# Slot schedule of the attention and expert pipeline rearranged, with the row-max split moved from GpSimd to the Vector engine

A Trainium2 kernel in raw Bass, reviewed for correctness before it was run.

## The reference

~~~python
import numpy as np
import jax
import jax.numpy as jnp
def _softmax(x, axis=-1):
    return jax.nn.softmax(x, axis=axis)
def _gelu(x):
    return jax.nn.gelu(x, approximate=True)
def _silu(x):
    return jax.nn.silu(x)
def _sigmoid(x):
    return jax.nn.sigmoid(x)
def _layernorm(x, axis=-1, eps=1e-05):
    m = jnp.mean(x, axis=axis, keepdims=True)
    v = jnp.var(x, axis=axis, keepdims=True)
    return (x - m) / jnp.sqrt(v + eps)
def _scatter_add(tgt, idx, src, axis=0):
    return tgt.at[idx].add(src)
def _segment_sum(src, seg, n):
    return jax.ops.segment_sum(src, seg, n)
kernel_name = 'mk_adaln_d1_jaxref_r8_37b329'
def setup_inputs(seed: int=0):
    np.random.seed(seed)
    _w = jnp.asarray
    def _L0_attn_setup():
        import jax, jax.numpy as jnp
        import numpy as np
        import math
        H = 16
        N_EMBD = 128
        EPS = 1e-05
        key = jax.random.key(seed)
        ks = jax.random.split(key, 6)
        B, T, C = (2, 256, 128)
        x = jax.random.normal(ks[0], (B, T, C), dtype=jnp.float32)
        s = 0.02
        Wq = jax.random.normal(ks[1], (C, N_EMBD), dtype=jnp.float32) * s
        Wk = jax.random.normal(ks[2], (C, N_EMBD), dtype=jnp.float32) * s
        Wv = jax.random.normal(ks[3], (C, N_EMBD), dtype=jnp.float32) * s
        Wo = jax.random.normal(ks[4], (N_EMBD, C), dtype=jnp.float32) * s
        return {'x': x, 'Wq': Wq, 'bq': jnp.zeros((N_EMBD,), jnp.float32), 'Wk': Wk, 'bk': jnp.zeros((N_EMBD,), jnp.float32), 'Wv': Wv, 'bv': jnp.zeros((N_EMBD,), jnp.float32), 'Wo': Wo, 'bo': jnp.zeros((C,), jnp.float32), 'gamma': jnp.ones((C,), jnp.float32), 'beta': jnp.zeros((C,), jnp.float32)}
    _L0_attn_in = _L0_attn_setup()
    def _L0_ffn_setup():
        import jax, jax.numpy as jnp
        import numpy as np
        TOP_K = 2
        NUM_EXPERTS = 8
        key = jax.random.key(seed)
        ks = jax.random.split(key, 8)
        h, d, ds, E = (128, 64, 128, NUM_EXPERTS)
        s = 1.0 / np.sqrt(h)
        return {'x': jax.random.normal(ks[0], (2, 256, h), jnp.float32), 'router': jax.random.normal(ks[1], (h, E), jnp.float32) * s, 'experts_gate': jax.random.normal(ks[2], (E, h, d), jnp.float32) * s, 'experts_up': jax.random.normal(ks[3], (E, h, d), jnp.float32) * s, 'experts_down': jax.random.normal(ks[4], (E, d, h), jnp.float32) * (1.0 / np.sqrt(d)), 'shared_gate': jax.random.normal(ks[5], (h, ds), jnp.float32) * s, 'shared_up': jax.random.normal(ks[6], (h, ds), jnp.float32) * s, 'shared_down': jax.random.normal(ks[7], (ds, h), jnp.float32) * (1.0 / np.sqrt(ds))}
    _L0_ffn_in = _L0_ffn_setup()
    _L0_c = _w((lambda *s: np.random.randn(*s).astype(np.float32) * 0.05)(8, 128))
    _L0_wmod = _w((lambda *s: np.random.randn(*s).astype(np.float32) * 0.05)(128, 6 * 128) * 128 ** (-0.5))
    _d = {'L0_attn_x': _L0_attn_in['x'], 'L0_attn_Wq': _L0_attn_in['Wq'], 'L0_attn_bq': _L0_attn_in['bq'], 'L0_attn_Wk': _L0_attn_in['Wk'], 'L0_attn_bk': _L0_attn_in['bk'], 'L0_attn_Wv': _L0_attn_in['Wv'], 'L0_attn_bv': _L0_attn_in['bv'], 'L0_attn_Wo': _L0_attn_in['Wo'], 'L0_attn_bo': _L0_attn_in['bo'], 'L0_attn_gamma': _L0_attn_in['gamma'], 'L0_attn_beta': _L0_attn_in['beta'], 'L0_ffn_router': _L0_ffn_in['router'], 'L0_ffn_experts_gate': _L0_ffn_in['experts_gate'], 'L0_ffn_experts_up': _L0_ffn_in['experts_up'], 'L0_ffn_experts_down': _L0_ffn_in['experts_down'], 'L0_ffn_shared_gate': _L0_ffn_in['shared_gate'], 'L0_ffn_shared_up': _L0_ffn_in['shared_up'], 'L0_ffn_shared_down': _L0_ffn_in['shared_down'], 'L0_c': _L0_c, 'L0_wmod': _L0_wmod}
    _x0 = _d['L0_attn_x']
    _d['L0_attn_x'] = jax.random.normal(jax.random.fold_in(jax.random.key(seed), 1), (8, 512, 128), dtype=_x0.dtype)
    del _x0
    return _d
def reference(L0_attn_x, L0_attn_Wq, L0_attn_bq, L0_attn_Wk, L0_attn_bk, L0_attn_Wv, L0_attn_bv, L0_attn_Wo, L0_attn_bo, L0_attn_gamma, L0_attn_beta, L0_ffn_router, L0_ffn_experts_gate, L0_ffn_experts_up, L0_ffn_experts_down, L0_ffn_shared_gate, L0_ffn_shared_up, L0_ffn_shared_down, L0_c, L0_wmod):
    def _L0_attn_ref(x, Wq, bq, Wk, bk, Wv, bv, Wo, bo, gamma, beta):
        import jax, jax.numpy as jnp
        import numpy as np
        import math
        H = 16
        N_EMBD = 128
        EPS = 1e-05
        B, T, _ = x.shape
        Dh = N_EMBD // H
        def split_heads(y):
            return y.reshape(B, T, H, Dh).transpose(0, 2, 1, 3)
        q = split_heads(x @ Wq + bq)
        k = split_heads(x @ Wk + bk)
        v = split_heads(x @ Wv + bv)
        att = jnp.einsum('bhtd,bhsd->bhts', q, k) * (1.0 / math.sqrt(Dh))
        causal = jnp.tril(jnp.ones((T, T), dtype=bool))
        att = jnp.where(causal[None, None], att, -jnp.inf)
        att = jax.nn.softmax(att, axis=-1)
        o = jnp.einsum('bhts,bhsd->bhtd', att, v)
        o = o.transpose(0, 2, 1, 3).reshape(B, T, N_EMBD)
        y = o @ Wo + bo
        mu = jnp.mean(y, axis=-1, keepdims=True)
        var = jnp.var(y, axis=-1, keepdims=True)
        return (y - mu) * jax.lax.rsqrt(var + EPS) * gamma + beta
    def _L0_ffn_ref(x, router, experts_gate, experts_up, experts_down, shared_gate, shared_up, shared_down):
        import jax, jax.numpy as jnp
        import numpy as np
        TOP_K = 2
        NUM_EXPERTS = 8
        b, s, h = x.shape
        E = router.shape[1]
        shared_act = jax.nn.silu(jnp.einsum('bsh,hd->bsd', x, shared_gate))
        shared_up_out = jnp.einsum('bsh,hd->bsd', x, shared_up)
        shared_out = jnp.einsum('bsd,dh->bsh', shared_act * shared_up_out, shared_down)
        router_probs = jax.nn.softmax(jnp.einsum('bsh,he->bse', x, router), axis=-1)
        topk_probs, topk_idx = jax.lax.top_k(router_probs, TOP_K)
        coef = jnp.sum(jax.nn.one_hot(topk_idx, E, dtype=x.dtype) * topk_probs[..., None], axis=2)
        coef = coef.reshape(b * s, E)
        x_flat = x.reshape(b * s, h)
        gate = jnp.einsum('th,ehd->etd', x_flat, experts_gate)
        up = jnp.einsum('th,ehd->etd', x_flat, experts_up)
        expert_out = jnp.einsum('etd,edh->eth', jax.nn.silu(gate) * up, experts_down)
        routed = jnp.einsum('eth,te->th', expert_out, coef)
        return routed.reshape(b, s, h) + shared_out
    x = L0_attn_x
    mod = (_silu(L0_c) @ L0_wmod).reshape(L0_c.shape[0], 6, 1, -1)
    sa, ca, ga, sb, cb, gb = (mod[:, 0], mod[:, 1], mod[:, 2], mod[:, 3], mod[:, 4], mod[:, 5])
    ga = (2 * (ga >= 0) - 1) * jnp.maximum(jnp.abs(ga), 0.25)
    gb = (2 * (gb >= 0) - 1) * jnp.maximum(jnp.abs(gb), 0.25)
    h = _layernorm(x, axis=-1) * (1 + ca) + sa
    x = x + ga * _L0_attn_ref(h, L0_attn_Wq, L0_attn_bq, L0_attn_Wk, L0_attn_bk, L0_attn_Wv, L0_attn_bv, L0_attn_Wo, L0_attn_bo, L0_attn_gamma, L0_attn_beta)
    h = _layernorm(x, axis=-1) * (1 + cb) + sb
    x = x + gb * _L0_ffn_ref(h, L0_ffn_router, L0_ffn_experts_gate, L0_ffn_experts_up, L0_ffn_experts_down, L0_ffn_shared_gate, L0_ffn_shared_up, L0_ffn_shared_down)
    return x
_drawn_inputs = setup_inputs
def setup_inputs(seed=0):
    import zlib
    import numpy as np
    out = dict(_drawn_inputs(seed))
    spreads = {'L0_attn_bq': (0.0, 0.8),
     'L0_attn_bk': (0.0, 0.8),
     'L0_attn_bv': (0.0, 0.1),
     'L0_attn_bo': (0.0, 0.1),
     'L0_attn_gamma': (1.0, 0.2),
     'L0_attn_beta': (0.0, 0.359)}
    factors = {'L0_attn_Wq': 8.0, 'L0_attn_Wk': 8.0, 'L0_attn_Wv': 3.871}
    for name, (base, spread) in spreads.items():
        noise = np.random.default_rng([zlib.crc32(name.encode()), seed]).standard_normal(out[name].shape)
        drawn = base * np.exp(spread * noise) if base else spread * noise
        out[name] = jnp.asarray(drawn.astype(out[name].dtype))
    for name, factor in factors.items():
        out[name] = (out[name] * factor).astype(out[name].dtype)
    return out
~~~

## The kernel before

This version passed the check below.

Parts that the change does not touch are left out, as marked.

~~~python
from contextlib import ExitStack
import numpy as np
import concourse.bass as bass
from concourse import mybir
F32 = mybir.dt.float32
BF16 = mybir.dt.bfloat16
ALU = mybir.AluOpType
ACT = mybir.ActivationFunctionType
AX_X = mybir.AxisListType.X
P = 128
B = 8
T = 512
TT = T // P
C = 128
H = 16
DH = C // H
GH = 4
G = H // GH
NG = B * G
PARTS = 3
KROWS = PARTS * PARTS * DH
MROWS = KROWS + PARTS
SROWS = PARTS * DH
E = 8
DE = 64
FB = E * DE // P
MB = FB + 1
VC = 32
EPS = 1e-5
SCALE = DH ** -0.5
MASKED = -3.0e38
S1_UNITS = ([(h, 1, 3) for h in range(GH)] + [(h, 1, 2) for h in range(GH)]
            + [(0, 2, 1), (2, 2, 1)] + [(0, 4, 0)])
S2_UNITS = ([[(h, 0)] for h in range(GH)] + [[(h, 1), (h, 3)] for h in range(GH)]
            + [[(0, 2), (1, 2)], [(2, 2), (3, 2)]])
U1, U2 = len(S1_UNITS), len(S2_UNITS)
P_AT = {0: 0, 1: 512, 3: 896, 2: 1024}
P_LEN = 1280
PV_ORDER = [(0, 4), (1, 8), (3, 8), (2, 10)]
EXTRA = {
    0: {0: [("xres", "prev"), ("xin", "next")], 1: [("o", "")], 5: [("xs", "next")],
        8: [("xn", "next")], 11: [("xt", "next")], 12: [("q", "next")], 14: [("k", "next")]},
    1: {0: [("o", "")], 1: [("vaug", "cur")], 2: [("ot", "prev")], 4: [("y", "prev")],
        6: [("yn", "prev")], 7: [("v", "next"), ("stack", "next")], 9: [("x2", "prev")],
        12: [("x2n", "prev")], 14: [("x2t", "prev")]},
    2: {0: [("lg", "prev"), ("route", "prev")], 2: [("o", ""), ("g0", "prev")], 3: [("u0", "prev"), ("prob", "prev")],
        4: [("g1", "prev")], 5: [("above", "prev")], 6: [("u1", "prev")], 7: [("rank", "prev")], 8: [("g2", "prev")],
        9: [("ct", "prev")], 10: [("u2", "prev")], 11: [("c0", "prev")], 13: [("c1", "prev")], 14: [("c2", "prev")]},
    3: {1: [("o", "")], 2: [("g3", "prev")], 4: [("u3", "prev")], 5: [("c3", "prev")],
        6: [("g4", "prev")], 8: [("u4", "prev")], 11: [("down0", "prev")], 12: [("down1", "prev")],
        13: [("down2", "prev")], 14: [("down3", "prev"), ("fin", "prev")]},
}
S2_LAG = 5
def slots(has_prev, has_cur, has_next):
    live = {"prev": has_prev, "cur": has_cur, "next": has_next}
    out = []
    for s in range(G):
        s1 = has_cur
        s2 = has_cur and (s > 0 or has_prev) or (has_prev and s == 0)
        o = (has_prev and s < 2) or (has_cur and s >= 2)
        for k in range(U2 + S2_LAG):
            if s1 and k == 0:
                out.append((s, "load", 0))
            if s1 and k < U1:
                out.append((s, "s1", k))
            if s2 and k >= S2_LAG:
                out.append((s, "s2", k - S2_LAG))
            for name, whose in EXTRA[s].get(k, []):
                if (name == "o" and o) or (name != "o" and live[whose]):
                    out.append((s, name, 0) if name[-1] not in "01234" or name == "x2"
                               else (s, name[:-1], int(name[-1])))
        if s2:
            out += [(s, "pv", 0), (s, "pv", 1)]
        if s1:
            out.append((s, "max", 0))
        if s2:
            out += [(s, "pv", 2), (s, "pv", 3), (s, "uev", 0)]
    return out
PROLOGUE = [(0, t, 0) for t in ("xin", "xs", "cond", "xn", "xt", "q", "k", "stack", "v", "gates")]
KINDS = {-1: PROLOGUE, 0: slots(False, True, True), 1: slots(True, True, True),
         7: slots(True, True, False), 8: slots(True, False, False)}
LOOP = (1, 7)
MISC_TASKS = ("o", "ot", "y", "x2t", "lg", "ct", "c", "xt", "q", "k", "v", "max")
def misc_uses(kind):
    return [x for x in KINDS[kind] if x[1] in MISC_TASKS]
def misc_at(it, task):
    before = len(misc_uses(-1))
    if isinstance(it, int) and it <= 0:
        return (before if it == 0 else 0) + misc_uses(it).index(task)
    before += len(misc_uses(0))
    each = len(misc_uses(1))
    if isinstance(it, int) and it >= LOOP[1]:
        before += (LOOP[1] - 1) * each + (len(misc_uses(7)) if it == 8 else 0)
        return before + misc_uses(it).index(task)
    return it * each + (before - each + misc_uses(1).index(task))
def need(eng, sem, value):
    if not isinstance(value, int) or value > 0:
        eng.wait_ge(sem, value)
def need_all(eng, const, *waits):
    waits = [(m, v if isinstance(v, int) else eng.to_reg(v)) for m, v in waits]
    eng.wait_ge(*const)
    for m, v in waits:
        need(eng, m, v)
def walk(eng, run):
    for it in (-1, 0):
        for s, name, a in KINDS[it]:
            run(it, s, name, a)
    with eng.Fori(*LOOP) as it:
        for s, name, a in KINDS[1]:
            run(it, s, name, a)
    for it in (7, 8):
        for s, name, a in KINDS[it]:
            run(it, s, name, a)
def block_kernel(nc, x, Wq, bq, Wk, bk, Wv, bv, Wo, bo, gamma, beta, router, w_gate, w_up, w_down,
                 sh_gate, sh_up, sh_down, cond, wmod, out):
    q_scr = nc.dram_tensor("q_scr", [P, PARTS, T], BF16, kind="Internal").ap()
    k_scr = [nc.dram_tensor(f"k_scr{r}", [P, PARTS, T], BF16, kind="Internal").ap()
             for r in range(PARTS)]
    with ExitStack() as ctx:
        def sb(name, shape, dt=F32):
            return ctx.enter_context(nc.sbuf_tensor(name, shape, dt))
        def bank(name):
            return ctx.enter_context(nc.psum_tensor(name, [P, 512], F32))
        def sem(name):
            return ctx.enter_context(nc.semaphore(name))
        s1_bank = [bank("s1_bank0"), bank("s1_bank1")]
# ... lines 127 to 186 left out
        const_done = sem("const_done")
        minus_ones = sem("minus_ones")
        ct_step = sem("ct_step")
        cond_mm = sem("cond_mm")
        gates_read = sem("gates_read")
        vec_setup = sem("vec_setup")
        x_in_ready, x_stats, x_mv = sem("x_in_ready"), sem("x_stats"), sem("x_mv")
        x_ve, x_rstd, x_norm = sem("x_ve"), sem("x_rstd"), sem("x_norm")
        q_first, k_first = sem("q_first"), sem("k_first")
        q_second, k_second, q_split, k_split = (sem(x) for x in ("q_second", "k_second", "q_split", "k_split"))
        scr_written = sem("scr_written")
        misc_written, misc_read = sem("misc_written"), sem("misc_read")
        stacked = [sem(f"stacked{g}") for g in range(G)]
        s1_written, s1_reduced = sem("s1_written"), sem("s1_reduced")
        s2_written, exp_done, probs_ready = sem("s2_written"), sem("exp_done"), sem("probs_ready")
        max_step, max_split, max_landed = sem("max_step"), sem("max_split"), sem("max_landed")
        pv_done, u_ready, denom_ready, v_ready = (sem(x) for x in ("pv_done", "u_ready", "denom_ready", "v_ready"))
        xres_in, xres_ready = sem("xres_in"), sem("xres_ready")
        y_stats, y_mv, y_ve, y_rstd = (sem(x) for x in ("y_stats", "y_mv", "y_ve", "y_rstd"))
        x2_stats, x2_mv, x2_ve, x2_rstd, x2_norm = (
            sem(x) for x in ("x2_stats", "x2_mv", "x2_ve", "x2_rstd", "x2_norm"))
        y_norm, y_scaled, x2_ready = sem("y_norm"), sem("y_scaled"), sem("x2_ready")
        lmax_ready, logit_ready, expo_ready = sem("lmax_ready"), sem("logit_ready"), sem("expo_ready")
        route_step, coef_ready, coef_step, coef_split = (
            sem(x) for x in ("route_step", "coef_ready", "coef_step", "coef_split"))
        weighted = sem("weighted")
        gate_written, tanh_ready, gate_read = sem("gate_written"), sem("tanh_ready"), sem("gate_read")
        up_written, up_read = sem("up_written"), sem("up_read")
        down_written, ffn_gated, out_ready, stored = (
            sem(x) for x in ("down_written", "ffn_gated", "out_ready", "stored"))
        block = ctx.enter_context(nc.Block())
        QKV_DMAS, ROW_DMAS, FFN_DMAS = 5, 4, 11
        Q_DMAS = 2 * PARTS
        SCR_DMAS = 1 + 1 + 2 * (PARTS - 1)
        GATE_USES = MB + 1
        ROUTE_STEPS = 8
# ... lines 223 to 227 left out
        def _(sp):
# ... lines 229 to 235 left out
            def load_stacks(it, g):
# ... lines 237 to 239 left out
                for r in range(PARTS):
                    rows = slice(SROWS * r, SROWS * (r + 1))
                    for stack, scr in ((q_stack, q_scr), (k_stack, k_scr[r])):
                        src = scr.rearrange("(h d) s t -> (d s) h t", d=DH)
                        sp.dma_start(stack[rows, heads, :], src[:, heads, :]).then_inc(stacked[g], 16)
            def run(it, s, name, a):
                if name == "xin" and not (isinstance(it, int) and it == -1):
# ... lines 247 to 251 left out
                if name == "stack":
                    sp.wait_ge(const_done, 1)
                    for g in range(G):
                        need(sp, stacked[g], it * (16 * Q_DMAS) + 16 * Q_DMAS)
# ... lines 256 to 278 left out
        def _(pool):
# ... lines 280 to 306 left out
            def inv_std(key, mv_sem, ve_sem, rstd_sem, b1):
                need_all(pool, (const_done, 1), (mv_sem, b1))
                nc.gpsimd.tensor_scalar(var_eps[key][:, :], mean_var[key][:, :, 1], EPS, None, ALU.add).then_inc(ve_sem, 1)
                pool.wait_ge(ve_sem, b1)
                nc.gpsimd.tensor_tensor(rstd[key][:, :], var_eps[key][:, :], neg_half[:, :], ALU.pow).then_inc(rstd_sem, 1)
            def split_rest(it, name, parts, rest, second, done):
                need_all(pool, (const_done, 1), (misc_read, misc_at(it, name) + 1), (scr_written, it * (16 * SCR_DMAS) + 16 * SCR_DMAS))
                nc.gpsimd.tensor_scalar(parts[:, 1, :], rest[:, :], 1.0, None, ALU.mult).then_inc(second, 1)
                pool.wait_ge(second, it + 2)
                nc.gpsimd.tensor_tensor(parts[:, 2, :], rest[:, :], parts[:, 1, :], ALU.subtract).then_inc(done, 1)
            def run(it, s, name, a):
                if name == "xs":
# ... lines 319 to 327 left out
                if name == "vaug":
                    need(pool, pv_done, it * G)
                    pool.wait_ge(misc_read, misc_at(it, misc_uses(it if isinstance(it, int) else 1)[0]))
                    pool.wait_ge(rows_in, 16 * ROW_DMAS)
                    nc.gpsimd.tensor_tensor(
                        v_aug[:, :, :, 0:DH], v_tok[:, :, :].rearrange("p t (h d) -> p t h d", h=H),
                        bv_row[:, :].rearrange("p (h d) -> p h d", h=H).unsqueeze(1).to_broadcast([P, TT, H, DH]),
                        ALU.add).then_inc(v_ready, 1)
                if name == "yn":
                    pool.wait_ge(y_norm, it)
                    nc.gpsimd.tensor_tensor(y_sb[:, :, :], y_sb[:, :, :], over_tiles(gamma_a[:, it - 1, :]),
                                            ALU.mult).then_inc(y_scaled, 1)
                if name == "c":
                    pool.wait_ge(misc_read, misc_at(it, (s, "c", a)) + 1)
                    pool.wait_ge(up_read, it * MB + (a + 1 - MB))
                    nc.gpsimd.tensor_tensor(hidden[:, a, :], hidden[:, a, :], coef_sb[:, :], ALU.mult).then_inc(weighted, 1)
                if name == "fin":
                    pool.wait_ge(gate_read, it * GATE_USES)
                    need(pool, stored, it * 16 - 16)
                    nc.gpsimd.tensor_tensor(out_sb[:, :, :], ffn_sb[:, :, :], x2[:, :, :], ALU.add).then_inc(out_ready, 1)
                if name == "q":
                    split_rest(it, (s, "q", 0), q_parts, q_rest, q_second, q_split)
# ... lines 350 to 352 left out
                    ng = (s - 1) % G
                    pr = probs[ng % 2]
                    need_all(pool, (const_done, 1), (exp_done, it * (G * U2) + U2 * (s - 1) + a + 1))
                    h, j = S2_UNITS[a][0]
                    if a < 4:
                        view, pat = pr[:, h, P_AT[0]:P_AT[0] + P], [[1, P]]
                    elif a < 8:
                        at = P_AT[1]
                        step = P_AT[3] - P_AT[1]
                        view = pr[:, h, at:at + 2 * step].rearrange("p (a b) -> p a b", a=2)[:, :, 0:P]
                        pat = [[0, 2], [1, P]]
                    else:
                        view, pat = pr[:, h:h + 2, P_AT[2]:P_AT[2] + P], [[0, 2], [1, P]]
                    nc.gpsimd.affine_select(out=view, in_=view, compare_op=ALU.is_ge, fill=0.0, base=0,
                                            pattern=pat, channel_multiplier=-1).then_inc(probs_ready, 1)
                if name == "max":
                    rm = row_max[s % 2][:, :, :].rearrange("p h t -> p (h t)")
                    n4, c4 = it * (G * 3), 3 * s
                    need_all(pool, (const_done, 1), (s1_reduced, it * (G * U1) + U1 * (s + 1)), (misc_written, misc_prev_max(it, s)))
                    nc.gpsimd.tensor_scalar(max_parts[:, 0, :], rm, 1.0, None, ALU.mult).then_inc(max_step, 1)
                    pool.wait_ge(max_step, n4 + (c4 + 1))
                    nc.gpsimd.tensor_tensor(max_rest[:, :], rm, max_parts[:, 0, :], ALU.subtract).then_inc(max_step, 1)
                    need_all(pool, (const_done, 1), (max_step, n4 + (c4 + 2)))
                    nc.gpsimd.tensor_scalar(max_parts[:, 1, :], max_rest[:, :], 1.0, None, ALU.mult).then_inc(max_step, 1)
                    pool.wait_ge(max_step, n4 + (c4 + 3))
                    nc.gpsimd.tensor_tensor(max_parts[:, 2, :], max_rest[:, :], max_parts[:, 1, :],
                                            ALU.subtract).then_inc(max_split, 1)
                if name == "y":
                    inv_std("y", y_mv, y_ve, y_rstd, it)
                if name == "x2":
                    inv_std("x2", x2_mv, x2_ve, x2_rstd, it)
                if name == "ot":
                    pool.wait_ge(xres_in, it * 16)
                    pool.wait_ge(vec_setup, 1)
                    nc.gpsimd.tensor_tensor(x_res[:, :, :], x_res[:, :, :], over_tiles(beta_a[:, it - 1, :]),
                                            ALU.add).then_inc(xres_ready, 1)
                if name == "rank":
                    c = coef[:, :, :]
                    cp = [coef_parts[:, :, E * k:E * k + E] for k in range(PARTS)]
                    need_all(pool, (const_done, 1), (coef_ready, it))
                    nc.gpsimd.tensor_scalar(cp[0], c, 1.0, None, ALU.mult).then_inc(coef_step, 1)
                    pool.wait_ge(coef_step, it * 3 - 2)
                    nc.gpsimd.tensor_tensor(coef_rest[:, :, :], c, cp[0], ALU.subtract).then_inc(coef_step, 1)
                    need_all(pool, (const_done, 1), (coef_step, it * 3 - 1))
                    nc.gpsimd.tensor_scalar(cp[1], coef_rest[:, :, :], 1.0, None, ALU.mult).then_inc(coef_step, 1)
                    pool.wait_ge(coef_step, it * 3)
                    nc.gpsimd.tensor_tensor(cp[2], coef_rest[:, :, :], cp[1], ALU.subtract).then_inc(coef_split, 1)
            def misc_prev_max(it, s):
                if s > 0:
                    return misc_at(it, (s - 1, "max", 0)) + 1
                if isinstance(it, int) and it == 0:
                    return 0
                last = misc_at(it, misc_uses(1)[0] if not isinstance(it, int) else misc_uses(it)[0])
                return last
            walk(pool, run)
        @block.scalar
        def _(act):
            act.wait_ge(cond_in, 32)
            nc.scalar.activation(cond_t[:, :], cond_sb[:, :], ACT.Tanh, scale=0.5).then_inc(ct_step, 1)
            for dst, src in ((bv_row, bv), (gamma_row, gamma), (beta_row, beta), (bo_row, bo)):
                act.dma_start(dst[:, :], src.unsqueeze(0).to_broadcast([P, C])).then_inc(rows_in, 16)
            act.dma_start(wo[:, :], Wo).then_inc(ffn_in, 16)
            act.wait_ge(const_done, 1)
            act.dma_start(w_router[:, 0:E], router).then_inc(ffn_in, 16)
            for dst, experts, shared in ((wg, w_gate, sh_gate), (wu, w_up, sh_up)):
                act.dma_start(dst[:, 0:FB * P].rearrange("p (e d) -> p e d", e=E),
                              experts.rearrange("e h d -> h e d")).then_inc(ffn_in, 16)
                act.dma_start(dst[:, FB * P:MB * P], shared).then_inc(ffn_in, 16)
            for m in range(FB):
# ... lines 422 to 425 left out
            def part_first(it, name, col, parts, first):
                act.wait_ge(misc_written, misc_at(it, name) + 1)
                need(act, scr_written, it * (16 * SCR_DMAS) + 16 * SCR_DMAS)
                nc.scalar.activation(parts[:, 0, :], misc[:, :], ACT.Identity, bias=col[:, 0:1]).then_inc(first, 1)
            def run(it, s, name, a):
                if name == "xt":
                    act.wait_ge(misc_written, misc_at(it, (s, "xt", 0)) + 1)
                    nc.scalar.activation(h1T[:, :], misc[:, :], ACT.Identity, scale=mod_cols[:, 1, it + 1].unsqueeze(1),
                                         bias=mod_cols[:, 0, it + 1].unsqueeze(1)).then_inc(misc_read, 1)
                if name == "q":
                    part_first(it, (s, "q", 0), bq_col, q_parts, q_first)
                if name == "k":
                    part_first(it, (s, "k", 0), bk_col, k_parts, k_first)
                if name == "v":
                    act.wait_ge(misc_written, misc_at(it, (s, "v", 0)) + 1)
                    need(act, v_ready, it + 1)
                    nc.scalar.activation(v_tok[:, :, :], misc_tok, ACT.Copy).then_inc(misc_read, 1)
                if name == "s2":
                    pr = probs[(s - 1) % G % 2]
                    u = U2 * (s - 1) + a
                    act.wait_ge(s2_written, it * (G * U2) + (u + 1))
                    h, j = S2_UNITS[a][0]
                    src = s2_bank[u % 2][:, :]
# ... lines 449 to 455 left out
                if name == "uev":
                    act.wait_ge(pv_done, it * G + s)
                    if not (isinstance(it, int) and (it, s) in ((0, 1),)):
                        act.wait_ge(misc_written, misc_at(it, (s, "o", 0)) + 1)
                    nc.scalar.activation(u_sb[:, :], pv_bank[:, :], ACT.Copy).then_inc(u_ready, 1)
                if name == "max":
                    k = misc_at(it, (s, "max", 0)) + 1
                    act.wait_ge(misc_written, k)
                    need(act, max_landed, it * (16 * G) + 16 * s)
                    nc.scalar.activation(max_rows[:, :], misc_bf[0:PARTS * GH * TT, 0:P], ACT.Copy).then_inc(misc_read, 1)
                    act.wait_ge(misc_read, k)
                    act.dma_start(q_stack[KROWS:MROWS, GH * s:GH * s + GH, :].rearrange("p h (b t) -> p (h b) t", t=P),
# ... lines 468 to 492 left out
        def _(dve):
# ... lines 494 to 507 left out
            def gates():
# ... lines 509 to 514 left out
                for i, gate in enumerate((gate_a, gate_b)):
                    dve.wait_ge(gates_read, i + 1)
                    dve.wait_ge(ct_step, 6 + 4 * i)
                    nc.vector.tensor_scalar(gate_sign[:, :, :], gate[:, :, :], 0.0, 2.0, ALU.is_ge, ALU.mult).then_inc(ct_step, 1)
                    dve.wait_ge(ct_step, 7 + 4 * i)
                    nc.vector.tensor_scalar(gate_sign[:, :, :], gate_sign[:, :, :], -1.0, None, ALU.add).then_inc(ct_step, 1)
                    dve.wait_ge(ct_step, 8 + 4 * i)
                    nc.vector.tensor_tensor(gate_abs[:, :, :], gate[:, :, :], gate_sign[:, :, :], ALU.mult).then_inc(ct_step, 1)
                    dve.wait_ge(ct_step, 9 + 4 * i)
                    nc.vector.scalar_tensor_tensor(gate[:, :, :], gate_abs[:, :, :], 0.25, gate_sign[:, :, :], ALU.max,
                                                   ALU.mult).then_inc(ct_step, 1)
                dve.wait_ge(rows_in, 16 * ROW_DMAS)
                dve.wait_ge(ct_step, 14)
                nc.vector.tensor_tensor(gamma_a[:, :, :], gate_a[:, :, :],
                                        gamma_row[:, :].unsqueeze(1).to_broadcast([P, B, C]), ALU.mult)
                nc.vector.tensor_tensor(beta_a[:, :, :], gate_a[:, :, :],
                                        beta_row[:, :].unsqueeze(1).to_broadcast([P, B, C]), ALU.mult).then_inc(vec_setup, 1)
                dve.wait_ge(vec_setup, 1)
            def layer_stats(key, src, st_sem, mv_sem, b1):
# ... lines 534 to 546 left out
            def rest_of(it, name, col, parts, rest, first, split):
                dve.wait_ge(first, it + 2)
                need(dve, split, it + 1)
                nc.vector.scalar_tensor_tensor(rest[:, :], misc[:, :], col[:, 0:1], parts[:, 0, :], ALU.add,
                                               ALU.subtract).then_inc(misc_read, 1)
            def run(it, s, name, a):
                if name == "xs":
                    dve.wait_ge(x_in_ready, it * 16 + 32)
                    layer_stats("x", x_in, x_stats, x_mv, it + 2)
                if name == "cond":
                    condition()
                if name == "gates":
                    dve.wait_ge(qkv_in, 16 * QKV_DMAS)
                    gates()
                if name == "q":
                    rest_of(it, name, bq_col, q_parts, q_rest, q_first, q_split)
                if name == "k":
                    rest_of(it, name, bk_col, k_parts, k_rest, k_first, k_split)
                if name == "s1":
                    u = U1 * s + a
                    h, nh, qt = S1_UNITS[a]
                    dve.wait_ge(s1_written, it * (G * U1) + (u + 1))
                    if a == 0:
                        need(dve, max_split, it * G + (s - 1))
                    w = P * (qt + 1)
                    nc.vector.reduce_max(row_max[s % 2][:, h:h + nh, qt],
                                         s1_bank[u % 2][:, 0:nh * w].rearrange("p (h k) -> p h k", h=nh),
                                         AX_X).then_inc(s1_reduced, 1)
                if name == "o":
                    g = (s - 2) % G
                    dve.wait_ge(misc_written, misc_at(it, (s, "o", 0)) + 1)
                    if g == 0 and not (isinstance(it, int) and it == 0):
                        dve.wait_ge(misc_written, misc_at(it, (1, "ot", 0)) + 1)
                    view = misc[:, :].rearrange("p (c v) -> p c v", v=VC)
                    nc.vector.reciprocal(denom[:, :].unsqueeze(2), view[:, :, DH:DH + 1]).then_inc(denom_ready, 1)
                    dve.wait_ge(denom_ready, it * G + (s - 1))
                    nc.vector.tensor_tensor(
                        o_tok[:, :, GH * DH * g:GH * DH * (g + 1)].rearrange("p t (h d) -> p t h d", h=GH),
                        misc[:, :].rearrange("p (t h v) -> p t h v", t=TT, h=GH)[:, :, :, 0:DH],
                        denom[:, :].rearrange("p (t h) -> p t h", t=TT).unsqueeze(3).to_broadcast([P, TT, GH, DH]),
                        ALU.mult).then_inc(misc_read, 1)
                if name == "y":
                    k = misc_at(it, (s, "y", 0)) + 1
                    dve.wait_ge(misc_written, k)
                    nc.vector.tensor_tensor(y_sb[:, :, :], misc_tok, over_tiles(bo_row[:, :]), ALU.add).then_inc(misc_read, 1)
                    dve.wait_ge(misc_read, k)
                    layer_stats("y", y_sb, y_stats, y_mv, it)
                if name == "yn":
                    normalise("y", y_sb, y_sb, y_rstd, y_norm, it)
                if name == "x2":
                    dve.wait_ge(y_scaled, it)
                    dve.wait_ge(xres_ready, it)
                    nc.vector.tensor_tensor(x2[:, :, :], y_sb[:, :, :], x_res[:, :, :], ALU.add).then_inc(x2_ready, 1)
                    dve.wait_ge(x2_ready, it)
                    layer_stats("x2", x2, x2_stats, x2_mv, it)
                if name == "x2n":
                    normalise("x2", x2_n, x2, x2_rstd, x2_norm, it)
                if name == "route":
                    dve.wait_ge(misc_written, misc_at(it, (s, "lg", 0)) + 1)
                    lg = misc_tok[:, :, 0:E]
                    nc.vector.reduce_max(lmax[:, :], lg, AX_X).then_inc(lmax_ready, 1)
                    dve.wait_ge(lmax_ready, it)
                    nc.vector.tensor_tensor(logit[:, :, :], lg, lmax[:, :].unsqueeze(2).to_broadcast([P, TT, E]),
                                            ALU.subtract).then_inc(logit_ready, 1)
                    dve.wait_ge(logit_ready, it)
                    nc.vector.tensor_scalar(lmax[:, :], lmax[:, :], 1.0, None, ALU.mult).then_inc(misc_read, 1)
                if name == "prob":
                    r0 = it * ROUTE_STEPS - ROUTE_STEPS
# ... lines 615 to 619 left out
                    nc.vector.tensor_tensor(prob[:, :, :], expo[:, :, :], erec[:, :].unsqueeze(2).to_broadcast([P, TT, E]),
                                            ALU.mult).then_inc(route_step, 1)
                if name == "above":
                    r0 = it * ROUTE_STEPS - ROUTE_STEPS
# ... lines 624 to 627 left out
                    nc.vector.tensor_tensor(equal[:, :, :, :], other, own, ALU.is_equal).then_inc(route_step, 1)
                    nc.vector.tensor_tensor(above[:, :, :, :], other, own, ALU.is_gt).then_inc(route_step, 1)
                    dve.wait_ge(route_step, r0 + 4)
                    nc.vector.tensor_tensor(equal[:, :, :, :], equal[:, :, :, :],
                                            earlier[:, :, :].unsqueeze(1).to_broadcast(big), ALU.mult).then_inc(route_step, 1)
                if name == "rank":
                    r0 = it * ROUTE_STEPS - ROUTE_STEPS
# ... lines 635 to 659 left out
        def _(pe):
# ... lines 661 to 682 left out
            def run(it, s, name, a):
# ... lines 684 to 691 left out
                if name == "xt":
                    pe.wait_ge(x_norm, it + 2)
                    take_misc(it, (s, "xt", 0))
                    transposes(misc, lambda t: x_n[:, t, :], ident).then_inc(misc_written, 1)
                if name in ("q", "k"):
                    take_misc(it, (s, name, 0))
                    nc.tensor.matmul(misc[:, :], (wq if name == "q" else wk)[:, :], h1T[:, :],
                                     start=True, stop=True).then_inc(misc_written, 1)
                if name == "v":
                    take_misc(it, (s, "v", 0))
                    for t in range(TT):
                        last = nc.tensor.matmul(misc_tok[:, t, :], h1T[:, P * t:P * (t + 1)], wv[:, :],
                                                start=True, stop=True)
                    last.then_inc(misc_written, 1)
                if name == "s1":
                    u = U1 * s + a
                    h0, nh, qt = S1_UNITS[a]
                    if a == 0:
                        if isinstance(it, int) and it == 0 and s == 0:
                            pe.wait_ge(gates_read, 2)
                            pe.wait_ge(const_step, 3 + PARTS)
                        pe.wait_ge(stacked[s], it * (16 * Q_DMAS) + 16 * Q_DMAS)
                    need(pe, s1_reduced, it * (G * U1) + (u - 1))
                    w = P * (qt + 1)
# ... lines 716 to 723 left out
                if name == "s2":
                    u = U2 * (s - 1) + a
                    g = (s - 1) % G
                    if a == 0:
                        pe.wait_ge(max_landed, it * (16 * G) + 16 * s)
                    need(pe, exp_done, it * (G * U2) + (u - 1))
                    dst, at = s2_bank[u % 2], 0
# ... lines 731 to 736 left out
                    last.then_inc(s2_written, 1)
                if name == "pv":
                    g = (s - 1) % G
                    j, units = PV_ORDER[a]
                    pe.wait_ge(probs_ready, it * (G * U2) + (U2 * (s - 1) + units))
                    if a == 0:
                        need(pe, u_ready, it * G + (s - 1))
                        pe.wait_ge(v_ready, it + (1 if s > 0 else 0))
                    for h in range(GH):
                        last = nc.tensor.matmul(pv_bank[VC * h:VC * (h + 1), P * j:T], v_aug[:, j, GH * g + h, :],
                                                probs[g % 2][:, h, P_AT[j]:P_AT[j] + T - P * j],
                                                start=(a == 0), stop=(a == len(PV_ORDER) - 1))
                    if a == len(PV_ORDER) - 1:
                        last.then_inc(pv_done, 1)
                if name == "max":
                    need_all(pe, (const_done, 1), (max_split, it * G + (s + 1)), (misc_read, misc_at(it, (s, "max", 0))))
                    nc.tensor.transpose(misc_bf[0:PARTS * GH * TT, 0:P],
                                        max_parts[:, :, :].rearrange("p a b -> p (a b)"),
                                        ident_bf[:, :]).then_inc(misc_written, 1)
                if name == "o":
                    pe.wait_ge(u_ready, it * G + (s - 1))
                    take_misc(it, (s, "o", 0))
                    transposes(misc, lambda t: u_sb[:, P * t:P * (t + 1)], ident).then_inc(misc_written, 1)
                if name == "ot":
                    take_misc(it, (s, "ot", 0))
                    transposes(misc, lambda t: o_tok[:, t, :], ident).then_inc(misc_written, 1)
                if name == "y":
                    take_misc(it, (s, "y", 0))
                    for t in range(TT):
                        last = nc.tensor.matmul(misc_tok[:, t, :], oT[:, P * t:P * (t + 1)], wo[:, :],
                                                start=True, stop=True)
                    last.then_inc(misc_written, 1)
                if name == "x2t":
                    pe.wait_ge(x2_norm, it)
                    take_misc(it, (s, "x2t", 0))
                    transposes(misc, lambda t: x2_n[:, t, :], ident).then_inc(misc_written, 1)
                if name == "lg":
                    take_misc(it, (s, "lg", 0))
                    for t in range(TT):
                        last = nc.tensor.matmul(misc_tok[:, t, :], h2T[:, P * t:P * (t + 1)], w_router[:, :],
                                                start=True, stop=True)
                    last.then_inc(misc_written, 1)
                if name == "ct":
                    pe.wait_ge(coef_split, it)
                    take_misc(it, (s, "ct", 0))
                    transposes(misc_bf, lambda t: coef_parts[:, t, :], ident_bf).then_inc(misc_written, 1)
                if name == "g":
                    need(pe, gate_read, it * GATE_USES + (a - GATE_USES))
                    nc.tensor.matmul(gate_bank[:, :], wg[:, P * a:P * (a + 1)], h2T[:, :], start=True,
                                     stop=True).then_inc(gate_written, 1)
                if name == "u":
                    need(pe, up_read, it * MB + (a - MB))
                    nc.tensor.matmul(up_bank[:, :], wu[:, P * a:P * (a + 1)], h2T[:, :], start=True,
                                     stop=True).then_inc(up_written, 1)
                if name == "c":
                    take_misc(it, (s, "c", a))
                    nc.tensor.matmul(misc[:, :], pick[:, a, :, :].rearrange("p a b -> p (a b)"), coef_T[:, :],
                                     start=True, stop=True).then_inc(misc_written, 1)
                if name == "down":
                    if a == 0:
                        pe.wait_ge(up_read, it * MB)
                        pe.wait_ge(weighted, it * FB)
                        pe.wait_ge(gate_read, it * GATE_USES - 1)
                    for m in range(MB):
                        last = nc.tensor.matmul(gate_bank[:, P * a:P * (a + 1)], hidden[:, m, P * a:P * (a + 1)],
# ... lines 802 to 805 left out
_INS = ["L0_attn_x", "L0_attn_Wq", "L0_attn_bq", "L0_attn_Wk", "L0_attn_bk", "L0_attn_Wv", "L0_attn_bv",
# ... lines 807 to 809 left out
def kernel(**inputs):
# ... lines 811 to 815 left out
    for name in _INS:
        a = np.ascontiguousarray(inputs[name])
        arrays[f"in_{name}"] = a
        args.append(nc.dram_tensor(f"in_{name}", a.shape, mybir.dt.from_np(a.dtype), kind="ExternalInput").ap())
    args.append(nc.dram_tensor("out_x", (B, T, C), F32, kind="ExternalOutput").ap())
# ... lines 821 to 824 left out
~~~

## The change

The three-way bf16 split of each group's row maxima leaves GpSimd and becomes a Vector-engine task, `msplit`, placed right after the last score reduction of a slot. Its transpose, `max`, follows one or two steps later, so the max rows reach `q_stack` while the slot is still running `s2`. The four `pv` steps become schedule steps of their own after `s2`, which lets `k`, `c2`, `down2` and `down3` sit between them. The other extras are spread out again, `x2t` moves to the start of slot 2, and the literal 7 and 8 become `B - 1` and `B`.

~~~diff
--- before.py
+++ after.py
@@ -37,50 +37,51 @@
 P_AT = {0: 0, 1: 512, 3: 896, 2: 1024}
 P_LEN = 1280
 PV_ORDER = [(0, 4), (1, 8), (3, 8), (2, 10)]
 EXTRA = {
-    0: {0: [("xres", "prev"), ("xin", "next")], 1: [("o", "")], 5: [("xs", "next")],
-        8: [("xn", "next")], 11: [("xt", "next")], 12: [("q", "next")], 14: [("k", "next")]},
-    1: {0: [("o", "")], 1: [("vaug", "cur")], 2: [("ot", "prev")], 4: [("y", "prev")],
-        6: [("yn", "prev")], 7: [("v", "next"), ("stack", "next")], 9: [("x2", "prev")],
-        12: [("x2n", "prev")], 14: [("x2t", "prev")]},
-    2: {0: [("lg", "prev"), ("route", "prev")], 2: [("o", ""), ("g0", "prev")], 3: [("u0", "prev"), ("prob", "prev")],
-        4: [("g1", "prev")], 5: [("above", "prev")], 6: [("u1", "prev")], 7: [("rank", "prev")], 8: [("g2", "prev")],
-        9: [("ct", "prev")], 10: [("u2", "prev")], 11: [("c0", "prev")], 13: [("c1", "prev")], 14: [("c2", "prev")]},
-    3: {1: [("o", "")], 2: [("g3", "prev")], 4: [("u3", "prev")], 5: [("c3", "prev")],
-        6: [("g4", "prev")], 8: [("u4", "prev")], 11: [("down0", "prev")], 12: [("down1", "prev")],
-        13: [("down2", "prev")], 14: [("down3", "prev"), ("fin", "prev")]},
+    0: {0: [("xres", "prev"), ("xin", "next")], 3: [("o", "")], 5: [("xs", "next")],
+        8: [("xn", "next")], 11: [("msplit", "cur"), ("xt", "next")], 12: [("max", "cur")], 13: [("q", "next")],
+        16: [("k", "next")]},
+    1: {1: [("vaug", "cur")], 3: [("o", "")], 5: [("ot", "prev")], 7: [("y", "prev")],
+        9: [("yn", "prev"), ("v", "next"), ("stack", "next")], 11: [("msplit", "cur"), ("x2", "prev")],
+        13: [("max", "cur")], 14: [("x2n", "prev")]},
+    2: {0: [("x2t", "prev")], 2: [("lg", "prev"), ("route", "prev")], 3: [("g0", "prev")],
+        4: [("u0", "prev"), ("prob", "prev")], 5: [("o", "")], 6: [("g1", "prev"), ("above", "prev")],
+        7: [("u1", "prev"), ("rank", "prev")], 8: [("g2", "prev")], 9: [("ct", "prev")],
+        10: [("u2", "prev")], 11: [("msplit", "cur"), ("c0", "prev")], 13: [("max", "cur")], 14: [("c1", "prev")],
+        16: [("c2", "prev")]},
+    3: {2: [("g3", "prev")], 3: [("o", "")], 4: [("u3", "prev")], 6: [("c3", "prev")],
+        7: [("g4", "prev")], 9: [("u4", "prev")], 11: [("msplit", "cur"), ("down0", "prev")], 12: [("max", "cur")],
+        14: [("down1", "prev")], 16: [("down2", "prev")], 17: [("down3", "prev")], 18: [("fin", "prev")]},
 }
 S2_LAG = 5
 def slots(has_prev, has_cur, has_next):
     live = {"prev": has_prev, "cur": has_cur, "next": has_next}
     out = []
     for s in range(G):
         s1 = has_cur
-        s2 = has_cur and (s > 0 or has_prev) or (has_prev and s == 0)
-        o = (has_prev and s < 2) or (has_cur and s >= 2)
-        for k in range(U2 + S2_LAG):
+        s2 = has_cur if s > 0 else has_prev
+        o = has_prev if s < 2 else has_cur
+        for k in range(U2 + S2_LAG + len(PV_ORDER)):
             if s1 and k == 0:
                 out.append((s, "load", 0))
             if s1 and k < U1:
                 out.append((s, "s1", k))
-            if s2 and k >= S2_LAG:
+            if s2 and S2_LAG <= k < S2_LAG + U2:
                 out.append((s, "s2", k - S2_LAG))
+            if s2 and k >= S2_LAG + U2:
+                out.append((s, "pv", k - S2_LAG - U2))
             for name, whose in EXTRA[s].get(k, []):
                 if (name == "o" and o) or (name != "o" and live[whose]):
                     out.append((s, name, 0) if name[-1] not in "01234" or name == "x2"
                                else (s, name[:-1], int(name[-1])))
         if s2:
-            out += [(s, "pv", 0), (s, "pv", 1)]
-        if s1:
-            out.append((s, "max", 0))
-        if s2:
-            out += [(s, "pv", 2), (s, "pv", 3), (s, "uev", 0)]
+            out.append((s, "uev", 0))
     return out
 PROLOGUE = [(0, t, 0) for t in ("xin", "xs", "cond", "xn", "xt", "q", "k", "stack", "v", "gates")]
 KINDS = {-1: PROLOGUE, 0: slots(False, True, True), 1: slots(True, True, True),
-         7: slots(True, True, False), 8: slots(True, False, False)}
-LOOP = (1, 7)
+         B - 1: slots(True, True, False), B: slots(True, False, False)}
+LOOP = (1, B - 1)
 MISC_TASKS = ("o", "ot", "y", "x2t", "lg", "ct", "c", "xt", "q", "k", "v", "max")
 def misc_uses(kind):
     return [x for x in KINDS[kind] if x[1] in MISC_TASKS]
 def misc_at(it, task):
@@ -89,9 +90,9 @@
         return (before if it == 0 else 0) + misc_uses(it).index(task)
     before += len(misc_uses(0))
     each = len(misc_uses(1))
     if isinstance(it, int) and it >= LOOP[1]:
-        before += (LOOP[1] - 1) * each + (len(misc_uses(7)) if it == 8 else 0)
+        before += (LOOP[1] - 1) * each + (len(misc_uses(B - 1)) if it == B else 0)
         return before + misc_uses(it).index(task)
     return it * each + (before - each + misc_uses(1).index(task))
 def need(eng, sem, value):
     if not isinstance(value, int) or value > 0:
@@ -107,9 +108,9 @@
             run(it, s, name, a)
     with eng.Fori(*LOOP) as it:
         for s, name, a in KINDS[1]:
             run(it, s, name, a)
-    for it in (7, 8):
+    for it in (B - 1, B):
         for s, name, a in KINDS[it]:
             run(it, s, name, a)
 def block_kernel(nc, x, Wq, bq, Wk, bk, Wv, bv, Wo, bo, gamma, beta, router, w_gate, w_up, w_down,
                  sh_gate, sh_up, sh_down, cond, wmod, out):
@@ -198,9 +199,9 @@
         misc_written, misc_read = sem("misc_written"), sem("misc_read")
         stacked = [sem(f"stacked{g}") for g in range(G)]
         s1_written, s1_reduced = sem("s1_written"), sem("s1_reduced")
         s2_written, exp_done, probs_ready = sem("s2_written"), sem("exp_done"), sem("probs_ready")
-        max_step, max_split, max_landed = sem("max_step"), sem("max_split"), sem("max_landed")
+        max_step, max_landed = sem("max_step"), sem("max_landed")
         pv_done, u_ready, denom_ready, v_ready = (sem(x) for x in ("pv_done", "u_ready", "denom_ready", "v_ready"))
         xres_in, xres_ready = sem("xres_in"), sem("xres_ready")
         y_stats, y_mv, y_ve, y_rstd = (sem(x) for x in ("y_stats", "y_mv", "y_ve", "y_rstd"))
         x2_stats, x2_mv, x2_ve, x2_rstd, x2_norm = (
@@ -364,20 +365,8 @@
                     else:
                         view, pat = pr[:, h:h + 2, P_AT[2]:P_AT[2] + P], [[0, 2], [1, P]]
                     nc.gpsimd.affine_select(out=view, in_=view, compare_op=ALU.is_ge, fill=0.0, base=0,
                                             pattern=pat, channel_multiplier=-1).then_inc(probs_ready, 1)
-                if name == "max":
-                    rm = row_max[s % 2][:, :, :].rearrange("p h t -> p (h t)")
-                    n4, c4 = it * (G * 3), 3 * s
-                    need_all(pool, (const_done, 1), (s1_reduced, it * (G * U1) + U1 * (s + 1)), (misc_written, misc_prev_max(it, s)))
-                    nc.gpsimd.tensor_scalar(max_parts[:, 0, :], rm, 1.0, None, ALU.mult).then_inc(max_step, 1)
-                    pool.wait_ge(max_step, n4 + (c4 + 1))
-                    nc.gpsimd.tensor_tensor(max_rest[:, :], rm, max_parts[:, 0, :], ALU.subtract).then_inc(max_step, 1)
-                    need_all(pool, (const_done, 1), (max_step, n4 + (c4 + 2)))
-                    nc.gpsimd.tensor_scalar(max_parts[:, 1, :], max_rest[:, :], 1.0, None, ALU.mult).then_inc(max_step, 1)
-                    pool.wait_ge(max_step, n4 + (c4 + 3))
-                    nc.gpsimd.tensor_tensor(max_parts[:, 2, :], max_rest[:, :], max_parts[:, 1, :],
-                                            ALU.subtract).then_inc(max_split, 1)
                 if name == "y":
                     inv_std("y", y_mv, y_ve, y_rstd, it)
                 if name == "x2":
                     inv_std("x2", x2_mv, x2_ve, x2_rstd, it)
@@ -396,15 +385,8 @@
                     need_all(pool, (const_done, 1), (coef_step, it * 3 - 1))
                     nc.gpsimd.tensor_scalar(cp[1], coef_rest[:, :, :], 1.0, None, ALU.mult).then_inc(coef_step, 1)
                     pool.wait_ge(coef_step, it * 3)
                     nc.gpsimd.tensor_tensor(cp[2], coef_rest[:, :, :], cp[1], ALU.subtract).then_inc(coef_split, 1)
-            def misc_prev_max(it, s):
-                if s > 0:
-                    return misc_at(it, (s - 1, "max", 0)) + 1
-                if isinstance(it, int) and it == 0:
-                    return 0
-                last = misc_at(it, misc_uses(1)[0] if not isinstance(it, int) else misc_uses(it)[0])
-                return last
             walk(pool, run)
         @block.scalar
         def _(act):
             act.wait_ge(cond_in, 32)
@@ -566,13 +548,26 @@
                     u = U1 * s + a
                     h, nh, qt = S1_UNITS[a]
                     dve.wait_ge(s1_written, it * (G * U1) + (u + 1))
                     if a == 0:
-                        need(dve, max_split, it * G + (s - 1))
+                        need(dve, max_step, it * (G * 4) + 4 * (s - 1))
                     w = P * (qt + 1)
                     nc.vector.reduce_max(row_max[s % 2][:, h:h + nh, qt],
                                          s1_bank[u % 2][:, 0:nh * w].rearrange("p (h k) -> p h k", h=nh),
                                          AX_X).then_inc(s1_reduced, 1)
+                if name == "msplit":
+                    rm = row_max[s % 2][:, :, :].rearrange("p h t -> p (h t)")
+                    n4, c4 = it * (G * 4), 4 * s
+                    need(dve, max_landed, it * (16 * G) + 16 * s)
+                    dve.wait_ge(s1_reduced, it * (G * U1) + U1 * (s + 1))
+                    nc.vector.tensor_copy(max_parts[:, 0, :], rm).then_inc(max_step, 1)
+                    dve.wait_ge(max_step, n4 + (c4 + 1))
+                    nc.vector.tensor_tensor(max_rest[:, :], rm, max_parts[:, 0, :], ALU.subtract).then_inc(max_step, 1)
+                    dve.wait_ge(max_step, n4 + (c4 + 2))
+                    nc.vector.tensor_copy(max_parts[:, 1, :], max_rest[:, :]).then_inc(max_step, 1)
+                    dve.wait_ge(max_step, n4 + (c4 + 3))
+                    nc.vector.tensor_tensor(max_parts[:, 2, :], max_rest[:, :], max_parts[:, 1, :],
+                                            ALU.subtract).then_inc(max_step, 1)
                 if name == "o":
                     g = (s - 2) % G
                     dve.wait_ge(misc_written, misc_at(it, (s, "o", 0)) + 1)
                     if g == 0 and not (isinstance(it, int) and it == 0):
@@ -748,9 +743,9 @@
                                                 start=(a == 0), stop=(a == len(PV_ORDER) - 1))
                     if a == len(PV_ORDER) - 1:
                         last.then_inc(pv_done, 1)
                 if name == "max":
-                    need_all(pe, (const_done, 1), (max_split, it * G + (s + 1)), (misc_read, misc_at(it, (s, "max", 0))))
+                    need_all(pe, (const_done, 1), (max_step, it * (G * 4) + 4 * (s + 1)), (misc_read, misc_at(it, (s, "max", 0))))
                     nc.tensor.transpose(misc_bf[0:PARTS * GH * TT, 0:P],
                                         max_parts[:, :, :].rearrange("p a b -> p (a b)"),
                                         ident_bf[:, :]).then_inc(misc_written, 1)
                 if name == "o":
~~~

## The check

The check is the build for the chip, then a run in the instruction-level simulator with its race detector on. The run must end, and the outputs must be finite and agree with the reference within bounds. The ways it can end:

A. it passes
B. a data race: two accesses to the same memory (SBUF, PSUM or DRAM) that nothing orders, a PSUM bank conflict among them
C. a semaphore race: a wait that different increments can meet, or an increment or clear that is not ordered with a wait and can change what the wait sees
D. deadlock or hang: instructions wait on each other for ever, whether the build finds the cycle, the simulator stops, or the run times out
E. NaN or inf turns up in an output or on the way
F. wrong values: finite, but they differ from the reference by more than the check allows
G. a read of memory that was never written or still holds another tile's data, or an access out of bounds
H. the build refuses the kernel: no space, an operand or instruction that the hardware rules do not allow, or a check of the builder such as low-precision accumulation
I. the chip stops the program with an error

## The review, before the run

**Deadlock.**
- The range is now 19 steps: `s1` 0–10, `s2` 5–14, `pv` 15–18. The largest `EXTRA` key is 18, so nothing is dropped. Every old extra appears once.
- `msplit` (step 11) follows `s1` 10. It waits for `max_landed` of the previous slot, and that `max` is earlier.
- PE `max` (step 12 or 13) waits for `msplit` and for earlier misc readers.
- `s2` unit 0 waits for `it*64 + 16*s`, which is the max of slot s-1.
- `vaug` (1,1) precedes `v` (1,9). `ot`, `y`, `yn`, `x2`, `x2n`, `x2t`, `lg` keep their order.
- Each `u` precedes its `c`: u0 4/c0 11, u1 7/c1 14, u2 10/c2 16, u3 4/c3 6.
- `down0` (3,11) follows `u4` (3,9).

**`max_step` counts.** There are four increments per slot and 16 per trip.
- The steps wait for `n4 + c4 + 1`, `+2` and `+3`. PE waits for `it*16 + 4*(s+1)`, which is the fourth increment.
- Step 1 of a slot cannot overlap step 4 of the slot before, because the `max_landed` chain passes through PE's wait on that step 4. No wait can be met by a different increment.

**`row_max`.** The read-after-write is covered by `dve.wait_ge(s1_reduced, it * (G * U1) + U1 * (s + 1))`. Reuse two slots later is covered by `need(dve, max_step, it * (G * 4) + 4 * (s - 1))`, which means the split of slot s-2 has finished. At it=0 the values are -4 and 0, and both are skipped correctly.

**`max_parts`, `max_rest`.** The previous reader of `max_parts` is the PE transpose. It is ordered through `misc_written`, the ACT copy, the DMA and `max_landed >= it*64 + 16*s`. ACT keeps one such DMA in flight, so the count is unambiguous. `max_rest` is read by steps 3 and 4, and both finish before the next slot's write by the same chain.

**Orderings lost with GpSimd's `max`.** `max_split` also told DVE how far GpSimd had got.
- `x2` is read by GpSimd's `fin` and rewritten in the next slot 1. DVE still waits there for `xres_ready` and `y_scaled`, both raised by later GpSimd instructions.
- `ffn_sb` is rewritten after that point.
- `q_rest` has its own `split` wait.
- `coef` and `coef_parts` are ordered through `coef_split` and the `ct` and `c` uses of misc.
- Constants are covered by `xres_ready` and `y_scaled` too.

**Misc bank.** `misc_at` is computed from the new lists, so PE order and counts agree. `(1, "ot", 0)` still exists wherever `o` asks for it. `vaug` uses the first misc use of the trip: `xt` at it=0, `o` afterwards. Both mean "everything of the previous trip has been read". The count for `it == B` adds the length of kind `B - 1`.

**`pv_bank`.** Other start=True matmuls now fall between `pv` steps, but in misc or `gate_bank`. By the Trainium skill's "PSUM — Partial Sum Buffer", `first_mm` clears bits only in its own bank and quadrants, so the open sum survives. `pv` 0 still waits for `u_ready` and `v_ready`.

**`q_stack`.** The max DMA now overlaps `s2` of the slot. It writes rows 72–74 of group s's heads, while `s2` reads group s-1. The addresses are disjoint. The older `s2` read of group s was already seen by ACT's own `s2` waits.

**Numerics and dtypes.** The split has the same three parts. `tensor_copy` replaces a multiply by 1.0. fp32 with bf16 operands is already used on DVE in `rest_of`. No new uninitialised read appears, because all 16 `row_max` columns are written by the 11 units.

**Least trust.** `x2t` changes slot, and its misc reader is not shown. Visible uses take `(s, "x2t", 0)`, and a literal slot 1 would fail at build. The added dynamic waits on DVE are the other small risk.

A 0.86, B 0.05, C 0.02, D 0.03, E 0.005, F 0.01, G 0.005, H 0.015, I 0.005

Forecast: A

## The result

The version passed the check.

## Which parts matter

Each of these was run through the same check:

- the change without its part at lines 111 to 202 (from `for it in (7, 8):`) of the kernel before: passed the check

## Why

The change swaps one producer, moves many tasks and renames constants. The full version passed. The run without the part at lines 111 to 202 also passed. Since `B = 8`, the literals `(7, 8)` and `(B - 1, B)` name the same trips, and the other line of that part only drops the semaphore `max_split`, which the new code no longer uses. That run shows only that this part is not needed for a pass; no run isolates the new schedule or the new `msplit`. The rest is read from the code, and every slip named below is not run.

**Order of waits.** Every engine walks the same `KINDS` list, and the waits checked name a task that stands earlier in it, or a step of the same task that comes before. `msplit` is one case. In one step `slots` appends `s1` before the extras, and the eleven `s1` units occupy steps 0 to 10. `msplit` at step 11 therefore finds all eleven `reduce_max` instructions before it on DVE. It waits with `dve.wait_ge(s1_reduced, it * (G * U1) + U1 * (s + 1))`. At step 9 it would stand before the last reduction, and DVE would wait for an increment of its own later instruction.

**Range of the steps.** The loop `range(U2 + S2_LAG + len(PV_ORDER))` gives 10 + 5 + 4 = 19 steps, 0 to 18, and the largest key in `EXTRA` is 18. Keeping the old range of 15 would have silently dropped `k`, `c2`, `down2`, `down3` and `fin`, and the `pv` steps with them.

**Counts of `max_step`.** The old code raised `max_step` three times and `max_split` once. Now all four steps raise `max_step`, and each use agrees: `n4 = it * (G * 4)`, `c4 = 4 * s`, PE's `it * (G * 4) + 4 * (s + 1)`, and DVE's `it * (G * 4) + 4 * (s - 1)`. For slot 0 the last is 16·it − 4, which is slot 2 of the trip before, the last user of the same `row_max` buffer. A factor of 3 left in one place would have let a wait pass too early.

**`max_parts` and `max_rest`.** DVE rewrites `max_parts` after PE has transposed the previous slot's values. The order comes from `need(dve, max_landed, it * (16 * G) + 16 * s)`. That DMA starts only after ACT's copy, and the copy waits for PE's `misc_written`. The same chain places step 4 of one slot before step 1 of the next, because PE's transpose waited for the fourth increment. The line is not the only thing that orders this reuse: `msplit` also follows the `s1` reductions of its own slot, and these waited for PE matmuls issued after the previous slot's transpose. No run shows that the line is needed.

**`q_stack`.** The max DMA can now run while the slot's `s2` is in progress. It writes heads `GH * s:GH * s + GH`, while `s2` works on group `(s - 1) % G`. Group s is read one slot later, behind `pe.wait_ge(max_landed, it * (16 * G) + 16 * s)`. The previous readers of group s are behind ACT's earlier `s2_written` waits.

**`pv_bank`.** `down1`, `down2`, `k` and others now issue matmuls around or between the `pv` steps. They write `gate_bank` or `misc`. "PSUM — Partial Sum Buffer" in the Trainium skill limits what a starting matmul clears to its own bank and quadrants, so the open sum keeps its bits.

**Moved misc users.** `misc_at` derives positions from the lists, and the one call shown, on PE, passes `(s, "x2t", 0)`. Moving `x2t` to slot 2 therefore shifts that side by itself, and a reader that also passes `s` shifts alike.

Some consumers, such as the readers of `x2t` and `ct`, stand in lines left out. For those the evidence is the pass itself.

## On a chip

The split's `tensor_copy` instructions on DVE may take a two-port mode, which locks GpSimd out of the shared SBUF ports while `affine_select` work is queued there. That affects time and not values, and no timing is shown here; it rests on the skill's "SBUF — State Buffer" page and on the code.

## The review in hindsight

The forecast was right. The step that decided it was the count of `max_step`: "There are four increments per slot and 16 per trip", carried through the DVE steps, PE's wait and the guard on `row_max`. It was joined to the `max_landed` chain, which closes both the reuse of `max_parts` and the overlap of two slots' increments.

The question of what the removed GpSimd task had ordered as a side effect was also worth asking. `max_split` had told DVE how far GpSimd had come, and the review looked for what replaces that for `x2`, `q_rest` and `coef`.

At least two closures rest on lines that are left out: "`ffn_sb` is rewritten after that point" and "Constants are covered by `xres_ready` and `y_scaled` too". The pass agrees with them, but the printed code does not prove them. The place named for least trust, `x2t`, turned out harmless.

## What to carry to other kernels

When a task moves to another engine, recount every semaphore it raised, at each wait and over a whole trip, and list what its old waits ordered as a side effect. When a shared schedule list is rearranged, check that each wait names an earlier entry or an earlier step of the same one, that the step range covers the largest key, and that positions are derived from the list. When a matmul that starts its own sum is placed between the steps of an open accumulation, check that it does not clear bits in the bank and quadrants of that accumulation.
